# A change to a kernel

A Trainium2 kernel in raw Bass. Each change is traced through the code before it is run; then its result is given, and at the end why.

## The inputs

From the reference program:

~~~python
kernel_name = 'mk_flamingo_gated_d2_seqx_r8_0cca89'
~~~

The reference program's inputs, by name, type and shape:

~~~text
x: float32 [2, 512, 128]
ctx_1024: float32 [2, 32, 128]
mask_Bx1xSxS2_bk1: bool [2, 1, 512, 32]
g_xattn: float32 [2]
g_ffn: float32 [2]
L0_xattn_Wq: float32 [128, 128]
L0_xattn_bq: float32 [128]
L0_xattn_Wk: float32 [128, 128]
L0_xattn_bk: float32 [128]
L0_xattn_Wv: float32 [128, 128]
L0_xattn_bv: float32 [128]
L0_xattn_Wo: float32 [128, 128]
L0_xattn_bo: float32 [128]
L0_ffn_gamma1: float32 [128]
L0_ffn_Wq: float32 [128, 128]
L0_ffn_bq: float32 [128]
L0_ffn_Wdown: float32 [128, 64]
L0_ffn_bdown: float32 [64]
L0_ffn_Wup: float32 [64, 256]
L0_ffn_bup: float32 [256]
L0_ffn_Wo: float32 [128, 128]
L0_ffn_bo: float32 [128]
L0_ffn_gamma2: float32 [128]
L0_ffn_Wg: float32 [128, 8]
L0_ffn_bg: float32 [8]
L0_ffn_We: float32 [8, 128, 128]
L1_xattn_Wq: float32 [128, 128]
L1_xattn_bq: float32 [128]
L1_xattn_Wk: float32 [128, 128]
L1_xattn_bk: float32 [128]
L1_xattn_Wv: float32 [128, 128]
L1_xattn_bv: float32 [128]
L1_xattn_Wo: float32 [128, 128]
L1_xattn_bo: float32 [128]
L1_ffn_Wr: float32 [128, 64]
L1_ffn_br: float32 [64]
L1_ffn_Wup: float32 [64, 128, 32]
L1_ffn_bup: float32 [64, 32]
L1_ffn_Wgate: float32 [64, 128, 32]
L1_ffn_bgate: float32 [64, 32]
L1_ffn_Wdown: float32 [64, 32, 128]
L1_ffn_bdown: float32 [64, 128]
~~~

## The kernel

This version passes the check below. Parts that the changes do not touch are left out, as marked.

~~~python
from contextlib import ExitStack
import concourse.bass as bass
from concourse import mybir
ALU = mybir.AluOpType
ACT = mybir.ActivationFunctionType
AX = mybir.AxisListType
F32 = mybir.dt.float32
F32R = mybir.dt.float32r
U8 = mybir.dt.uint8
def at_least(eng, sem, value):
    if value > 0:
        eng.wait_ge(sem, value)
class Steps:
    def __init__(self, eng, sem):
        self.eng, self.sem, self.n = eng, sem, 0
    def mark(self, ins):
        ins.then_inc(self.sem, 1)
        self.n += 1
        return self.n
    def wait(self, n=None):
        self.eng.wait_ge(self.sem, self.n if n is None else n)
def gated_layers(nc, a, out):
    B, S, D = a["x"].shape
# ... lines 24 to 26 left out
    T = B * S
    P = 128
    NT = T // P
    TB = S // P
    L = a["L0_ffn_Wdown"].shape[1]
    E0 = a["L0_ffn_We"].shape[0]
    E1, _, EH = a["L1_ffn_Wup"].shape
    G = 64
    NG = T // G
    BUDGET = NG * 16
    NC = E1 * EH // P
# ... lines 38 to 41 left out
    SC = float(HD) ** -0.5
    HALF = T // 2
    GH = HALF // G
    assert P == D and B == 2 and HALF == S == 512 and 2 * E1 == P and H * C == 512
    with ExitStack() as ctx:
        def sb(name, shape, dt=F32):
            return ctx.enter_context(nc.sbuf_tensor(name, shape, dt))
        def bank(name):
            return ctx.enter_context(nc.psum_tensor(name, [P, 512], F32))
        def sem(name):
            return ctx.enter_context(nc.semaphore(name))
        def before(name, shape, dt=F32):
# ... lines 54 to 60 left out
        brow = sb("brow", [P, 8 * D + E0 + E1])
# ... lines 62 to 71 left out
        wr = sb("wr", [P, E1])
        w_up_gate = sb("w_up_gate", [P, 2, E1, EH])
        wup, wgate = w_up_gate[:, 0], w_up_gate[:, 1]
        wdn = sb("wdn", [P, NC, D])
        bdn = sb("bdn", [P, 2, D])
        bug_in = sb("bug_in", [2 * NC, P])
        bug = sb("bug", [P, 2, NC])
        ident = sb("ident", [P, P])
        row0 = sb("row0", [P, P])
        headmask = sb("headmask", [P, H])
        jmask = sb("jmask", [P, CH])
        eps = sb("eps", [P, 3])
        neg = sb("neg", [P, 1])
# ... lines 85 to 95 stand in the diff
        hg_high = sb("hg_high", [P, NC // 2, T])
        assert 2 * 2 * H * H * HD == NC // 2 * T
        hg_low = sb("hg_low", [P, NC // 2, T])
        early = hg_low[:, :, :].rearrange("p c t -> p (c t)")
        def hidden_values(c, b):
            return (hg_low, hg_high)[c // (NC // 2)][:, c % (NC // 2), b * HALF:(b + 1) * HALF]
        taken = [0]
        def shared(*dims):
            n = 1
            for d in dims:
                n *= d
            part = early[:, taken[0]:taken[0] + n]
# ... lines 108 to 110 left out
            return part.rearrange(f"p ({' '.join(names)}) -> p {' '.join(names)}", **dict(zip(names, dims)))
# ... lines 112 to 115 left out
        w_in = [shared(4, D) for _ in (0, 1)]
        kblk = [shared(B, H, C) for _ in (0, 1)]
# ... lines 118 to 156 left out
        grec = sb("grec", [P, NT])
        rmx = sb("rmx", [P, NT])
        rex = sb("rex", [P, 2, E1])
        rsum = sb("rsum", [P, NT])
        rrec = sb("rrec", [P, NT])
        rsc = sb("rsc", [P, TB, 2, E1])
        rT = sb("rT", [P, HALF])
        sorts = sb("sorts", [P, 2, HALF])
        sort = [sorts[:, i, :] for i in (0, 1)]
        gs = sb("gs", [P, GH])
# ... lines 167 to 173 stand in the diff
        cum = sb("cum", [P, HALF])
        eq = sb("eq", [P, HALF])
        fs = sb("fs", [P, HALF])
        silu = sb("silu", [P, 4, HALF])
        e = (e0, silu[:, 0:2, :])
        eT = (eT0, silu[:, 2:4, :])
        gsb = sb("gsb", [P, 3, HALF])
        FLAGS = 6
        larger = gsb[:, :, :].rearrange("p a t -> p (a t)").bitcast(mybir.dt.bfloat16).rearrange("p (k t) -> p k t", k=FLAGS)
        split_scores = sb("split_scores", [P, 2, HALF], F32R)
        fsr = sb("fsr", [P, 2, HALF], F32R)
        hgate = allgs[:, :].rearrange("p (e d) -> p e d", e=E0)
# ... lines 186 to 189 left out
        diag = fT[:, :].rearrange("p (c q) -> p c q", c=GH)
        res = allgs[:, :].rearrange("p (t d) -> p t d", t=NT)
        pTA, pTB, pS0, pS1, pE0, pE1, pO, pW = [bank(n) for n in ("pTA", "pTB", "pS0", "pS1", "pE0", "pE1", "pO", "pW")]
        pS, pE = (pS0, pS1), (pE0, pE1)
        BC = (pS0, pS1, pTA, pTB)
# ... lines 195 to 215 left out
        vec_steps = sem("vec_steps")
# ... lines 217 to 252 left out
        den_ps = sem("den_ps")
        up_ps = sem("up_ps")
        gate_ps = sem("gate_ps")
        silu_done = sem("silu_done")
        hg_done = sem("hg_done")
        rT_low = sem("rT_low")
        compared = sem("compared")
        counted = sem("counted")
        mask_done = sem("mask_done")
# ... lines 262 to 267 stand in the diff
        h_done = sem("h_done")
        down_used = sem("down_used")
        res_done = sem("res_done")
        BO0, BOF, BO1, BV0, BV1, BQKV = (i * D for i in range(6))
        BG = BQKV + 3 * D
        BR = BG + E0
        ORDER = {
            "tensor": """
                AY0 SV0 AQ0 SU0+1 AY1 AS0 AQ1+1 AY2 AS1 SU2 AT0 AQ2 SU4 AV0 SU5 AY3 AS2 AO0 AT1 AP0 AQ3 AV1 AT2 AO1+1 AP1
# ... lines 277 to 309 left out
        SPARE = {(word[:2], int(word[2:])): int(n) for word, _, n in ORDER["tensor"] if n}
        ORDER = {engine: [(word[:2], int(word[2:])) for word, _, _ in words] for engine, words in ORDER.items()}
# ... lines 312 to 314 left out
        for group, steps_in in IN_BANK.items():
            names = ("S0", "S1") if group == "S" else (group,)
            for k, step in enumerate(s for s in ORDER["tensor"] if s[0] in steps_in.split()):
# ... lines 318 to 322 left out
        bank_of = dict(score_bank, TA=pTA, TB=pTB, E=pE0, O=pO, W=pW)
        spare_values = ones[:, 0:256].bitcast(mybir.dt.bfloat16)
# ... lines 325 to 332 left out
        UNITS = [(c, b) for c in range(NC) for b in range(2)]
        SORT = []
        k = 2
        while k <= HALF:
# ... lines 337 to 342 left out
        MERGE = [(HALF, HALF // 2), (HALF, HALF // 4), (HALF, HALF // 8)]
        assert MERGE[-1][1] == G
        block = ctx.enter_context(nc.Block())
        @block.sync
        def _(sp):
# ... lines 348 to 378 left out
            for i, w in enumerate(("bup", "bgate")):
                sp.dma_start(bug_in[i * NC:(i + 1) * NC, :],
                             a["L1_ffn_" + w].rearrange("(c j) h -> c (j h)", j=EC)).then_inc(ld_bug, 16)
            for name, at, n in (("L0_ffn_bq", BQKV, D), ("L0_ffn_bo", BOF, D), ("L0_ffn_bg", BG, E0),
                                ("L1_xattn_bo", BO1, D), ("L1_ffn_br", BR, E1)):
                sp.dma_start(brow[0:1, at:at + n], row(name)).then_inc(ld_rows[2], 16)
# ... lines 385 to 391 left out
            for b in range(2):
                sp.dma_start(bdn[b * E1:(b + 1) * E1, b, :], a["L1_ffn_bdown"]).then_inc(ld_up, 16)
# ... lines 394 to 399 left out
        def _(pool):
            steps = Steps(pool, pool_steps)
            def mask_from(tile, value, *selects):
                steps.mark(nc.gpsimd.memset(tile, value))
                for op, fill, base, pattern, mult in selects:
                    steps.wait()
                    steps.mark(nc.gpsimd.affine_select(out=tile, in_=tile, compare_op=op, fill=fill, base=base,
                                                       pattern=pattern, channel_multiplier=mult))
            mask_from(ident[:, :], 0.0, (ALU.not_equal, 1.0, 0, [[-1, P]], 1))
            steps.wait()
            nc.gpsimd.memset(neg[:, :], -1e9).then_inc(consts, 1)
            mask_from(row0[:, :], 0.0, (ALU.not_equal, 1.0, 0, [[0, P]], 1))
            mask_from(jmask[:, :], 1.0, (ALU.is_ge, 0.0, 0, [[-C, CH]], 1),
                      (ALU.is_ge, 0.0, C - 1, [[C, CH]], -1))
            mask_from(headmask[:, :], 1.0, (ALU.is_ge, 0.0, 0, [[-HD, H]], 1),
                      (ALU.is_ge, 0.0, HD - 1, [[HD, H]], -1))
            steps.wait()
            nc.gpsimd.memset(ones[:, :], 1.0).then_inc(consts, 1)
            def block_keys(l):
                pool.wait_ge(kT_done[l], 1)
                for b in range(B):
                    nc.gpsimd.tensor_tensor(
                        kblk[l][:, b, :, :],
                        kT[l][:, b * C:(b + 1) * C].unsqueeze(1).to_broadcast([P, H, C]),
                        headmask[:, :].unsqueeze(2).to_broadcast([P, H, C]), ALU.mult).then_inc(kblk_done, 1)
            block_keys(0)
            mask_from(swap[:, :], 0.0, (ALU.not_equal, 1.0, E1, [[-1, P]], 1), (ALU.not_equal, 1.0, -E1, [[-1, P]], 1))
            mask_from(samehalf[:, :].rearrange("p (b e) -> p b e", b=2), 1.0,
                      (ALU.is_ge, 0.0, 0, [[-E1, 2], [0, E1]], 1), (ALU.is_ge, 0.0, E1 - 1, [[E1, 2], [0, E1]], -1))
            mask_from(low2high[:, :].rearrange("p (b e) -> p b e", b=2), 1.0,
                      (ALU.is_ge, 0.0, E1 - 1, [[0, 2], [0, E1]], -1), (ALU.is_ge, 0.0, -1, [[1, 2], [0, E1]], 0))
            mask_from(upto[:, :], 1.0, (ALU.is_ge, 0.0, 0, [[1, P]], -1))
            steps.wait()
# ... lines 433 to 441 stand in the diff
                pool.wait_ge(ld_ffn0, 16 * 10)
                nc.gpsimd.tensor_scalar(wqkv[:, 0:D], fq_in[:, :], gam[:, 0:1], None, ALU.mult).then_inc(scaled0, 1)
                nc.gpsimd.tensor_scalar(wg[:, :], wg[:, :], gam[:, 1:2], None, ALU.mult).then_inc(scaled0, 1)
                we2 = we[:, :, :].rearrange("p e f -> p (e f)")
                pool.wait_ge(tg_done, 1)
                nc.gpsimd.tensor_scalar(we2, we2, gam[:, 1:2], tg[:, 2:3], ALU.mult, ALU.mult).then_inc(scaled0, 1)
            def normalise_b(t):
                pool.wait_ge(rstd_done[1], t + 1)
                nc.gpsimd.tensor_scalar(yAB[:, t, :], x[:, t, :], mv[:, NT + t, 0:1], ustd[:, t:t + 1],
                                        ALU.subtract, ALU.mult).then_inc(yB_done, 1)
            def mul_qk(t):
# ... lines 453 to 456 left out
                nc.gpsimd.tensor_tensor(prod[:, t % 2, :].rearrange("p (h g d) -> p h g d", h=H, g=H),
                                        q.unsqueeze(2).to_broadcast([P, H, H, HD]),
                                        k.unsqueeze(1).to_broadcast([P, H, H, HD]), ALU.mult).then_inc(mulqk, 1)
            def mul_av(t):
# ... lines 461 to 464 left out
                nc.gpsimd.tensor_tensor(prov[:, t % 2, :].rearrange("p (h d g) -> p h d g", h=H, d=HD),
                                        w.unsqueeze(2).to_broadcast([P, H, HD, H]),
                                        v.unsqueeze(1).to_broadcast([P, H, HD, H]), ALU.mult).then_inc(mulav, 1)
            def normalise_c(t):
# ... lines 469 to 471 left out
                nc.gpsimd.tensor_scalar(yC[:, t % 2, :], x[:, t, :], mv[:, n, 0:1], rstd[:, n:n + 1],
                                        ALU.subtract, ALU.mult).then_inc(yC_done, 1)
            for step, t in ORDER["gpsimd"]:
                {"SC": scale_weights, "KB": lambda _: block_keys(1), "BN": normalise_b, "BQ": mul_qk, "BA": mul_av,
# ... lines 476 to 478 left out
            for part in range(2):
                steps.wait()
                ins = nc.gpsimd.affine_select(out=spread_of, in_=spread_of.bitcast(F32), compare_op=ALU.not_equal, fill=1.0,
                                              base=-E1 * part, pattern=[[-EC, NC], [-1, EC], [0, EH]], channel_multiplier=1)
                if part == 0:
# ... lines 484 to 486 left out
            nc.gpsimd.tensor_tensor(split_scores[:, 1, :], rT[:, :], split_scores[:, 0, :].bitcast(F32),
                                    ALU.subtract).then_inc(rT_low, 1)
            pool.wait_ge(mask_done, 1)
            pool.wait_ge(fs_done, 2)
            nc.gpsimd.tensor_tensor(fs[:, :], gt[:, :], rT[:, :], ALU.mult).then_inc(fs_whole, 1)
        @block.scalar
        def _(act):
# ... lines 494 to 496 left out
            for i, g in enumerate(("g_xattn", "g_ffn")):
# ... lines 498 to 502 left out
            for name, at in (("L0_xattn_bv", BV0), ("L0_xattn_bo", BO0)):
                act.dma_start(brow[0:1, at:at + D], a[name].rearrange("(a n) -> a n", a=1)).then_inc(ld_rows[0], 16)
# ... lines 505 to 507 left out
            def setup0():
                act.wait_ge(setup_ps, 3)
                nc.scalar.activation(wT[0][:, 0, :], pE[0][:, 0:D], ACT.Copy).then_inc(wT_done, 1)
                nc.scalar.activation(wT[0][:, 2:4, :].rearrange("p i n -> p (i n)"), pE[0][:, D:3 * D],
                                     ACT.Copy).then_inc(wT_done, 1)
# ... lines 513 to 515 left out
            def weights_ready(k):
                in_bank(act, "SU", k)
                if k == 0:
                    nc.scalar.activation(wT[1][:, 0:3, :].rearrange("p i n -> p (i n)"), pTB[:, P:P + 3 * D],
                                         ACT.Copy).then_inc(emptied["TB"], 1)
                elif k == 1:
                    steps.mark(nc.scalar.activation(wT[1][:, 3, :], pTB[:, P:2 * P], ACT.Copy))
                    act.wait_ge(ld_b[1], 32)
                    steps.mark(nc.scalar.mul(bqs[:, 1:2], bcol[:, 2:3], SC))
                    nc.scalar.activation(bug[:, :, :].rearrange("p i c -> p (i c)"), pTB[:, 2 * P:2 * P + 2 * NC],
                                         ACT.Copy).then_inc(emptied["TB"], 1)
                elif k == 2:
                    nc.scalar.activation(kT[1][:, :], pTB[:, P:P + B * C], ACT.Identity, bias=bcol[:, 3:4]).then_inc(kT_done[1], 1)
                    nc.scalar.activation(wdT[:, :], pTB[0:L, 2 * P:2 * P + D], ACT.Copy).then_inc(emptied["TB"], 1)
                elif k == 4:
                    kv = pTB[:, P:P + 2 * D].rearrange("p (g k d) -> p k g d", g=H, k=2)
                    steps.mark(nc.scalar.activation(wqkv[:, D:2 * D].rearrange("p (g d) -> p g d", g=H), kv[:, 0], ACT.Copy,
                                                    scale=gam[:, 0:1]))
                    nc.scalar.activation(wqkv[:, 2 * D:3 * D].rearrange("p (d g) -> p g d", g=H), kv[:, 1], ACT.Copy,
                                         scale=gam[:, 0:1]).then_inc(emptied["TB"], 1)
            def rstd_of(stage, t):
                n = stage * NT + t
                act.wait_ge(stats[stage], t + 1)
                logs = steps.mark(nc.scalar.activation(lnv[:, n:n + 1], mv[:, n, 1:2], ACT.Ln, bias=eps[:, 0:1]))
                steps.wait(logs)
                nc.scalar.activation(rstd[:, n:n + 1], lnv[:, n:n + 1], ACT.Exp, scale=-0.5).then_inc(rstd_done[stage], 1)
            def scales_b(t):
# ... lines 543 to 547 left out
                nc.scalar.activation(ustd[:, t:t + 1], lnu[:, t:t + 1], ACT.Exp, scale=-0.5).then_inc(rstd_done[1], 1)
# ... lines 549 to 551 left out
                nc.scalar.activation(ratio[:, t:t + 1], lnu[:, t:t + 1], ACT.Exp, bias=half_ln[:, t:t + 1],
                                     scale=0.5).then_inc(ratio_done, 1)
            def copy_yT(stage, t):
# ... lines 555 to 561 left out
                nc.scalar.activation(dst, pTA[:, 0:P], ACT.Copy).then_inc(emptied["TA"], 1)
            def copy_q(l, t):
                in_bank(act, ("AQ", "CQ")[l], t)
                in_bank(act, ("AS", "CS")[l], t - 2)
                nc.scalar.activation(qT[:, l, t % 2, :], pTA[:, 256:256 + P], ACT.Identity,
                                     bias=bqs[:, l:l + 1], scale=SC).then_inc(emptied["TA"], 1)
# ... lines 568 to 570 left out
            def copy_eT(l, t):
                in_bank(act, ("AT", "CT")[l], t)
                in_bank(act, ("AV", "CV")[l], t - 2)
                nc.scalar.activation(eT[l][:, t % 2, :], pE0[:, :], ACT.Copy).then_inc(emptied["E"], 1)
            def copy_oT(stage, t):
                in_bank(act, "ABC"[stage] + "O", t)
                in_bank(act, "ABC"[stage] + "P", t - 2)
                nc.scalar.activation(oT[:, stage, t % 2, :], pTB[:, 0:P], ACT.Copy).then_inc(emptied["TB"], 1)
            def copy_qkv(t):
                in_bank(act, "BK", t)
                at_least(act, mulav, t - 3)
                nc.scalar.activation(qkv[:, t % 4, :], score_bank[place["BK", t]][:, 0:3 * D],
                                     ACT.Copy).then_inc(emptied[place["BK", t]], 1)
            def head_exponentials(t):
# ... lines 585 to 587 left out
                nc.scalar.activation(eB[:, t % 2, :], sB[:, t % 2, :], ACT.Exp, scale=SC).then_inc(eB_done, 1)
            def normalise_h2(t):
                act.wait_ge(xp_copied, t + 1)
                steps.mark(nc.scalar.activation(sq[:, :], xp[:, t % 2, :], ACT.Square, accum_out=ssq[:, t:t + 1]))
                steps.wait()
                steps.mark(nc.scalar.activation(lns[:, t:t + 1], ssq[:, t:t + 1], ACT.Ln, bias=eps[:, 2:3], scale=1.0 / D))
                steps.wait()
                steps.mark(nc.scalar.activation(rms[:, t:t + 1], lns[:, t:t + 1], ACT.Exp, scale=-0.5))
                steps.wait()
                in_bank(act, "BT", t - 2)
                nc.scalar.activation(h2[:, t % 2, :], xp[:, t % 2, :], ACT.Copy, scale=rms[:, t:t + 1]).then_inc(h2_done, 1)
            def copy_h2T(t):
                in_bank(act, "BT", t)
                in_bank(act, "BL", t - 1)
                nc.scalar.activation(h2T[:, :], pTB[:, P:2 * P], ACT.Copy).then_inc(emptied["TB"], 1)
            def gate_exponentials(t):
                act.wait_ge(gmx_done, t + 1)
                nc.scalar.activation(gex[:, t % 2, :], pW[:, 256:256 + E0], ACT.Exp, bias=gmx[:, t:t + 1],
                                     accum_out=gsum[:, t:t + 1]).then_inc(emptied["W"], 1)
            def gate_inputs(half, t):
                read_out(act, "BL", t)
                in_bank(act, ("BX", "BZ")[half], t - 1)
                for k in range(half * E0 // 2, (half + 1) * E0 // 2):
                    ins = nc.scalar.activation(hgate[:, k, :], h2[:, t % 2, :], ACT.Copy, scale=gex[:, t % 2, k:k + 1])
                ins.then_inc(hgate_done[half], 1)
            def copy_hgT(half, t):
                in_bank(act, ("BX", "BZ")[half], t)
                in_bank(act, "BM", t - 1)
                nc.scalar.activation(hgateT[:, half * 512:(half + 1) * 512], pE0[:, :], ACT.Copy).then_inc(emptied["E"], 1)
            def router_exponentials(t):
                act.wait_ge(rmx_done, t + 1)
                at_least(act, rsc_done, t - 1)
                nc.scalar.activation(rex[:, t % 2, :], score_bank[place["DL", t]][:, 0:E1], ACT.Exp, bias=rmx[:, t:t + 1],
                                     accum_out=rsum[:, t:t + 1]).then_inc(emptied[place["DL", t]], 1)
            def rest_of_rstd(_):
# ... lines 623 to 634 left out
                 "BH": normalise_h2, "BT": copy_h2T, "BL": gate_exponentials,
                 "BF": lambda t: gate_inputs(0, t), "BG": lambda t: gate_inputs(1, t),
                 "BX": lambda t: copy_hgT(0, t), "BZ": lambda t: copy_hgT(1, t), "BM": lambda t: rstd_of(2, t),
                 "CY": lambda t: copy_yT(2, t), "CQ": lambda t: copy_q(1, t), "CS": lambda t: exponentials(1, t),
                 "CT": lambda t: copy_eT(1, t), "CO": lambda t: copy_oT(2, t), "CP": lambda t: rstd_of(3, t),
                 "DY": lambda t: copy_yT(3, t), "DL": router_exponentials}[step](t)
            act.wait_ge(rT_ps, 1)
            nc.scalar.activation(rT[:, :], pTB[:, :], ACT.Copy).then_inc(rT_done, 1)
            nc.scalar.activation(split_scores[:, 0, :], pTB[:, :], ACT.Copy).then_inc(rT_done, 1)
            for u, (c, b) in enumerate(UNITS):
# ... lines 645 to 653 stand in the diff
            transpose = nc.tensor.transpose
            def bias(dst, row):
                mm(dst, row0[:, :], row, start=True, stop=False)
            def values(l, b, dst):
                at = (BV0, BV1)[l]
                bias(dst, brow[:, at:at + D])
                return mm(dst, ctx4[:, b, :, :].rearrange("p j k -> p (j k)"), wT[l][:, 2, :], start=False, stop=True)
            pe.wait_ge(consts, 1)
            pe.wait_ge(ld_ctx, 16)
            transpose(pO[:, 0:B * C], ctx_in[:, :], ident[0:B * C, 0:B * C]).then_inc(setup_ps, 1)
            pe.wait_ge(ld_w[0][0], 16)
            transpose(pE1[:, 0:D], w_in[0][:, 1, :], ident[:, :]).then_inc(setup_ps, 1)
# ... lines 666 to 668 left out
            for k, i in enumerate((0, 2, 3)):
                m = transpose(pE0[:, k * D:(k + 1) * D], w_in[0][:, i, :], ident[:, :])
            m.then_inc(setup_ps, 1)
            mm(pTA[:, 0:B * C], wT[0][:, 1, :], ctxT[:, :]).then_inc(setup_ps, 1)
            def keep_busy(step, t):
                if (step, t) in SPARE:
                    bank_free(pe, step, t)
                    for _ in range(SPARE[step, t]):
                        mm(bank_of[place[step, t]][:, :], spare_values[:, 0:P], spare_values)
            def values0(_):
# ... lines 679 to 681 left out
                values(0, 0, pW[:, 0:D])
                values(0, 1, pW[:, D:2 * D]).then_inc(filled["W"], 1)
            def weights_ready(k):
                bank_free(pe, "SU", k)
                if k == 0:
                    pe.wait_ge(ld_w[1][0], 16)
                    pe.wait_ge(ld_w[1][1], 48)
                    for i in range(3):
                        m = transpose(pTB[:, P + i * D:P + (i + 1) * D], w_in[1][:, i, :], ident[:, :])
                elif k == 1:
                    pe.wait_ge(ld_bug, 32)
                    transpose(pTB[:, P:2 * P], w_in[1][:, 3, :], ident[:, :])
                    m = transpose(pTB[:, 2 * P:2 * P + 2 * NC], bug_in[:, :], ident[0:2 * NC, 0:2 * NC])
                elif k == 2:
                    read_out(pe, "SU", 0)
                    pe.wait_ge(ld_ffn0, 16 * 10)
                    mm(pTB[:, P:P + B * C], wT[1][:, 1, :], ctxT[:, :])
                    m = transpose(pTB[0:L, 2 * P:2 * P + D], fdown_in[:, :], ident[:, :])
                elif k == 3:
                    read_out(pe, "SU", 0)
                    pe.wait_ge(ld_rows[1], 16)
                    values(1, 0, pTB[:, P:P + D])
                    m = values(1, 1, pTB[:, P + D:P + 2 * D])
                elif k == 4:
                    read_out(pe, "SU", 2)
                    m = mm(pTB[:, P:P + 2 * D], wdT[:, :], fup_in[:, :])
                elif k == 5:
                    pe.wait_ge(ld_ffn0, 16 * 10)
                    m = mm(pTB[0:1, P:P + 2 * D], bdown_col[:, :], fup_in[:, :])
                m.then_inc(filled["TB"], 1)
            def transpose_y(stage, t):
# ... lines 713 to 717 left out
                transpose(pTA[:, 0:P], src, ident[:, :]).then_inc(filled["TA"], 1)
            def queries(l, t):
# ... lines 720 to 728 left out
                mm(pTA[:, 256:256 + P], wT[l][:, 0, :], yT[:, 2 * l, t % 2, :]).then_inc(filled["TA"], 1)
            def scores(l, t):
# ... lines 731 to 734 left out
                mm(score_bank[place[s + "S", t]][:, :], qT[:, l, t % 2, :],
                   kblk[l][:, b, :, :].rearrange("p h k -> p (h k)")).then_inc(filled[place[s + "S", t]], 1)
            def transpose_e(l, t):
# ... lines 738 to 741 left out
                for c in range(HC):
                    m = transpose(pE0[:, c * P:(c + 1) * P], e[l][:, t % 2, c * P:(c + 1) * P], ident[:, :])
                m.then_inc(filled["E"], 1)
            def attend(l, t):
# ... lines 746 to 751 left out
                for c in range(HC):
                    m = mm(pO[:, c * w9:(c + 1) * w9], eT[l][:, t % 2, c * P:(c + 1) * P],
                           vblk[l][:, b, c, :, :].rearrange("p j d -> p (j d)"))
                m.then_inc(filled["O"], 1)
            def transpose_o(stage, t):
# ... lines 757 to 761 left out
                transpose(pTB[:, 0:P], o[:, stage, t % 2, :], ident[:, :]).then_inc(filled["TB"], 1)
            def project_o(stage, t):
# ... lines 764 to 767 left out
                at = (BO0, BOF, BO1)[stage]
                w = (wT[0][:, 3, :], fo[:, :], wT[1][:, 3, :])[stage]
                bias(pW[:, 0:D], brow[:, at:at + D])
                read_out(pe, step + "O", t)
                mm(pW[:, 0:D], oT[:, stage, t % 2, :], w, start=False, stop=True).then_inc(filled["W"], 1)
            def heads_qkv(t):
                bank = score_bank[place["BK", t]]
# ... lines 775 to 778 left out
                bias(bank[:, 0:3 * D], brow[:, BQKV:BQKV + 3 * D])
# ... lines 780 to 783 left out
                mm(bank[:, 0:3 * D], yT[:, 1, t % 2, :], wqkv[:, :], start=False, stop=True).then_inc(filled[place["BK", t]], 1)
            def transpose_h2(t):
                pe.wait_ge(h2_done, t + 1)
                bank_free(pe, "BT", t)
                transpose(pTB[:, P:2 * P], h2[:, t % 2, :], ident[:, :]).then_inc(filled["TB"], 1)
            def gate_logits(t):
                bank_free(pe, "BL", t)
                bias(pW[:, 256:256 + E0], brow[:, BG:BG + E0])
                read_out(pe, "BT", t)
                mm(pW[:, 256:256 + E0], h2T[:, :], wg[:, :], start=False, stop=True).then_inc(filled["W"], 1)
            def transpose_gated(half, t):
                pe.wait_ge(hgate_done[half], t + 1)
                bank_free(pe, ("BX", "BZ")[half], t)
                for k in range(E0 // 2):
                    m = transpose(pE0[:, k * P:(k + 1) * P], hgate[:, half * E0 // 2 + k, :], ident[:, :])
                m.then_inc(filled["E"], 1)
            def experts(t):
# ... lines 801 to 803 left out
                for k in range(E0):
                    m = mm(pO[:, P:2 * P], hgateT[:, k * P:(k + 1) * P], we[:, k, :], start=k == 0, stop=k == E0 - 1)
                m.then_inc(filled["O"], 1)
            def router(t):
                bank = score_bank[place["DL", t]]
                bank_free(pe, "DL", t)
                bias(bank[:, 0:E1], brow[:, BR:BR + E1])
# ... lines 811 to 813 left out
                mm(bank[:, 0:E1], yTD[:, t * P:(t + 1) * P], wr[:, :], start=False, stop=True).then_inc(filled[place["DL", t]], 1)
# ... lines 815 to 827 left out
            def transpose_scores():
                pe.wait_ge(rsc_done, NT)
                for j in range(TB):
                    m = transpose(pTB[:, j * P:(j + 1) * P], rsc[:, j, :, :].rearrange("p b e -> p (b e)"), ident[:, :])
                m.then_inc(rT_ps, 1)
            def hidden_product(dst, c, which, b):
                weights = (wup, wgate)[which][:, c * EC:(c + 1) * EC, :].rearrange("p j h -> p (j h)")
                return mm(dst, weights, yTD[:, b * HALF:(b + 1) * HALF])
            pe.wait_ge(ld_up, 16 * 5)
            for name, count in uses.items():
                pe.wait_ge(emptied[name], count)
            pe.wait_ge(oB_done, NT)
            pe.wait_ge(xp_copied, NT)
            pe.wait_ge(xp_done, NT)
            for u, (c, b) in enumerate(UNITS):
                at_least(pe, silu_done, u - 1)
                hidden_product(pS[b][:, :], c, 0, b).then_inc(up_ps, 1)
                if u == 0:
# ... lines 846 to 856 stand in the diff
                for k in range(TB):
                    c = f // GH * TB + k
# ... lines 859 to 882 stand in the diff
                if c == 0:
                    pe.wait_ge(fs_done, 2 * (b + 1))
                mm(BC[u % 4][:, :], sel[:, c, :], fsr[:, b, :]).then_inc(bc_ps, 1)
            for u in range(4):
                spread(u)
            for u, (c, b) in enumerate(TAIL):
                if u + 4 < len(TAIL):
                    spread(u + 4)
                if u == 5:
                    pe.wait_ge(fs_whole, 1)
                    for j in range(TB):
                        m = mm(pO[:, 2 * j:2 * j + 2], fs[:, j * P:(j + 1) * P], halfcol[:, :])
                    m.then_inc(den_ps, 1)
                pe.wait_ge(h_done, u + 1)
                for j in range(TB):
                    tokens = slice(j * P, (j + 1) * P)
                    if c == NC - 1:
                        mm(pE[b][:, tokens], fs[:, tokens], bdn[:, b, :], start=False, stop=False)
                    m = mm(pE[b][:, tokens], hidden_values(c, b)[:, tokens], wdn[:, c, :],
# ... lines 902 to 904 left out
        def _(dve):
# ... lines 906 to 908 left out
            for k, val in enumerate((1e-5, 1e-11, 1e-6)):
                v.memset(eps[:, k:k + 1], val).then_inc(eps_set, 1)
            v.memset(bdn[E1:P, 0, :], 0.0).then_inc(bdn_zero, 1)
            v.memset(bdn[0:E1, 1, :], 0.0).then_inc(bdn_zero, 1)
            def masked_values(l, b, src):
                vv = src.rearrange("p (c j d) -> p c j d", c=HC, j=CH)
                v.tensor_copy(vblk[l][:, b, :, :, HD], jmask[:, :].unsqueeze(1).to_broadcast([P, HC, CH]))
                v.tensor_tensor(vblk[l][:, b, :, :, 0:HD], vv,
                                jmask[:, :].unsqueeze(1).unsqueeze(3).to_broadcast([P, HC, CH, HD]),
                                ALU.mult).then_inc(vblk_done, 1)
            def setup0():
                dve.wait_ge(setup_ps, 1)
                v.tensor_copy(ctxT[:, :], pO[:, 0:B * C]).then_inc(ctx_done, 1)
                v.tensor_copy(ctx4[:, :, :, :], pO[:, 0:B * C].rearrange("p (b k) -> p b k", b=B).unsqueeze(2)
                              .to_broadcast([P, B, CH, C])).then_inc(ctx_done, 1)
                dve.wait_ge(setup_ps, 2)
                v.tensor_copy(wT[0][:, 1, :], pE[1][:, 0:D]).then_inc(wk_done, 1)
            def weights_ready(k):
                in_bank(dve, "SU", k)
                if k == 3:
                    for b in range(B):
                        masked_values(1, b, pTB[:, P + b * D:P + (b + 1) * D])
                    dve.wait_ge(vblk_done, 4)
                    v.memset(scale3[:, 0, 0:1], 0.0).then_inc(emptied["TB"], 1)
                elif k == 5:
                    kvp = pTB[0:1, P:P + 2 * D].rearrange("p (g k d) -> p k g d", g=H, k=2)
                    kvb = bup_row[:, :].rearrange("p (g k d) -> p k g d", g=H, k=2)
                    dve.wait_ge(ld_ffn0, 16 * 10)
                    steps.mark(v.tensor_tensor(brow[0:1, BQKV + D:BQKV + 2 * D].rearrange("p (g d) -> p g d", g=H),
                                               kvp[:, 0], kvb[:, 0], ALU.add))
                    steps.wait()
                    v.tensor_tensor(brow[0:1, BQKV + 2 * D:BQKV + 3 * D].rearrange("p (d g) -> p g d", g=H),
                                    kvp[:, 1], kvb[:, 1], ALU.add).then_inc(emptied["TB"], 1)
            def values0(_):
                dve.wait_ge(consts, 2)
                in_bank(dve, "SV", 0)
                for b in range(B):
                    masked_values(0, b, pW[:, b * D:(b + 1) * D])
# ... lines 947 to 949 left out
            def statistics(stage, *tiles):
# ... lines 951 to 953 left out
                for k, t in enumerate(tiles):
                    steps.wait(first + k)
                    v.bn_aggr(mv[:, stage * NT + t, :], st6[:, stage * NT + t, :]).then_inc(stats[stage], 1)
            def normalise(stage, t):
# ... lines 958 to 962 left out
                v.tensor_scalar(dst, x[:, t, :], mv[:, n, 0:1], rstd[:, n:n + 1],
                                ALU.subtract, ALU.mult).then_inc((yA_done, None, None, yD_done)[stage], 1)
            def rest_of_statistics(_):
                dve.wait_ge(ld_x[1], 16)
                statistics(0, *range(TB, NT))
            def rest_of_normalise(_):
                for t in range(TB, NT):
                    normalise(0, t)
            def shifted_scores(l, t):
                s = "AC"[l]
                bank = place[s + "S", t]
                s3 = score_bank[bank][:, :].rearrange("p (h k) -> p h k", h=H)
                in_bank(dve, s + "S", t)
                if l == 1:
                    if t == 0:
                        dve.wait_ge(ld_mask, 16)
                    steps.mark(v.copy_predicated(s3, maskt[:, t, :].unsqueeze(1).to_broadcast([P, H, C]),
                                                 neg[:, :].unsqueeze(2).to_broadcast([P, H, C])))
# ... lines 981 to 984 left out
                v.tensor_tensor(e[l][:, t % 2, :].rearrange("p (h k) -> p h k", h=H), s3,
                                mx[:, 2 * l, t % 2, :].unsqueeze(2).to_broadcast([P, H, C]),
                                ALU.subtract).then_inc(emptied[bank], 1)
            def attended(l, t):
# ... lines 989 to 999 left out
                v.tensor_tensor(o[:, stage, t % 2, :].rearrange("p (h d) -> p h d", h=H), o9[:, :, 0:HD],
                                rec[:, stage, t % 2, :].unsqueeze(2).to_broadcast([P, H, HD]),
                                ALU.mult).then_inc(emptied["O"], 1)
            def attention_added(l, t):
                s = "AC"[l]
                in_bank(dve, s + "P", t)
                v.scalar_tensor_tensor(out=x[:, t, :], in0=pW[:, 0:D], scalar=tg[:, l:l + 1], in1=x[:, t, :],
                                       op0=ALU.mult, op1=ALU.add).then_inc(emptied["W"], 1)
                read_out(dve, s + "P", t)
                statistics(2 * l + 1, t)
            def head_scores(t):
                dve.wait_ge(mulqk, t + 1)
                at_least(dve, sB_done, t)
                v.tensor_reduce(score_ps, prod[:, t % 2, :].rearrange("p (s d) -> p s d", d=HD),
                                AX.X, ALU.add).then_inc(redqk, 1)
# ... lines 1015 to 1022 left out
            def head_sums(t):
                dve.wait_ge(eB_done, t + 1)
                v.tensor_reduce(den[:, 1, t % 2, :], eB[:, t % 2, :].rearrange("p (h g) -> p h g", h=H),
                                AX.X, ALU.add).then_inc(sumB, 1)
# ... lines 1027 to 1029 left out
            def head_values(t):
                dve.wait_ge(mulav, t + 1)
                at_least(dve, oB_done, t)
                v.tensor_reduce(oraw, prov[:, t % 2, :].rearrange("p (s g) -> p s g", g=H),
                                AX.X, ALU.add).then_inc(redav, 1)
# ... lines 1035 to 1037 left out
                v.tensor_tensor(o[:, 1, t % 2, :].rearrange("p (h d) -> p h d", h=H),
                                oraw.rearrange("p (h d) -> p h d", h=H),
                                rec[:, 1, t % 2, :].unsqueeze(2).to_broadcast([P, H, HD]),
                                ALU.mult).then_inc(oB_done, 1)
            def heads_added(t):
# ... lines 1043 to 1047 left out
                v.scalar_tensor_tensor(out=xp_ps, in0=yAB[:, t, :], scalar=ratio[:, t:t + 1], in1=pW[:, 0:D],
                                       op0=ALU.mult, op1=ALU.add).then_inc(emptied["W"], 1)
# ... lines 1050 to 1052 left out
                v.scalar_tensor_tensor(out=x[:, t, :], in0=xp_ps, scalar=tg[:, 2:3], in1=x[:, t, :],
                                       op0=ALU.mult, op1=ALU.add).then_inc(xp_done, 1)
            def gate_maximum(t):
                in_bank(dve, "BL", t)
                v.tensor_reduce(gmx[:, t:t + 1], pW[:, 256:256 + E0], AX.X, ALU.max, negate=True).then_inc(gmx_done, 1)
            def experts_added(t):
# ... lines 1059 to 1063 left out
                v.scalar_tensor_tensor(out=x[:, t, :], in0=pO[:, P:2 * P], scalar=grec[:, t:t + 1], in1=x[:, t, :],
                                       op0=ALU.mult, op1=ALU.add).then_inc(emptied["O"], 1)
                read_out(dve, "BM", t)
                statistics(2, t)
            def router_maximum(t):
                in_bank(dve, "DL", t)
                v.tensor_reduce(rmx[:, t:t + 1], score_bank[place["DL", t]][:, 0:E1], AX.X, ALU.max,
                                negate=True).then_inc(rmx_done, 1)
            def router_scores(t):
# ... lines 1073 to 1075 left out
                v.tensor_scalar(rsc[:, t % TB, t // TB, :], rex[:, t % 2, :], rrec[:, t:t + 1], None,
                                ALU.mult).then_inc(rsc_done, 1)
# ... lines 1078 to 1082 left out
            v.tensor_scalar(kT[0][:, :], pTA[:, 0:B * C], bcol[:, 1:2], None, ALU.add).then_inc(kT_done[0], 1)
# ... lines 1084 to 1110 left out
            def hidden_units(first, last):
                for u in range(first, last):
                    c, b = UNITS[u]
                    dve.wait_ge(gate_ps, u + 1)
                    dve.wait_ge(silu_done, u + 1)
                    v.scalar_tensor_tensor(out=hidden_values(c, b), in0=pE[b][:, :], scalar=bug[:, 1, c:c + 1],
                                           in1=silu[:, u % 4, :], op0=ALU.add, op1=ALU.mult).then_inc(hg_done, 1)
            src = rT
            stage_no = 0
            units = 0
            for k, j in SORT:
# ... lines 1122 to 1124 left out
                due = max(0, min(len(UNITS), (stage_no - 2) * len(UNITS) // (len(SORT) - 2)))
# ... lines 1126 to 1128 left out
            lo, hi = slice(0, E1), slice(E1, P)
# ... lines 1130 to 1133 left out
            steps.mark(v.tensor_tensor(dst[lo, :], src[lo, :], other[lo, ::-1], ALU.max))
            steps.mark(v.tensor_tensor(dst[hi, :], src[hi, :], other[hi, ::-1], ALU.min))
            src = dst
            stage_no += 1
            steps.wait()
            for k, j in MERGE:
                exchange(src, sort[stage_no % 2], k, j)
                src = sort[stage_no % 2]
                stage_no += 1
                steps.wait()
# ... lines 1144 to 1158 stand in the diff
            dve.wait_ge(counted, 2 * GH)
            steps.mark(v.tensor_copy(count, pE0[:, 0:GH]))
            steps.wait()
# ... lines 1162 to 1200 stand in the diff
                of = slice(b * E1, (b + 1) * E1)
                for part in range(2):
                    v.tensor_tensor(fsr[part * E1:(part + 1) * E1, b, :], gt[of, :],
                                    split_scores[of, part, :].bitcast(F32), ALU.mult).then_inc(fs_done, 1)
            chosen_scores(0)
            dve.wait_ge(hg_done, len(UNITS))
            def results(b):
                dve.wait_ge(down_used, NC * (b + 1))
                for j in range(TB):
                    t = b * TB + j
                    v.scalar_tensor_tensor(out=res[:, t, :], in0=pE[b][:, j * P:(j + 1) * P],
                                           scalar=rden[:, b, j:j + 1], in1=x[:, t, :],
                                           op0=ALU.mult, op1=ALU.add).then_inc(res_done, 1)
            for u, (c, b) in enumerate(TAIL):
                dve.wait_ge(bc_ps, u + 1)
                part = hidden_values(c, b)
                v.tensor_tensor(part, BC[u % 4][:, :], part, ALU.mult).then_inc(h_done, 1)
                if u == 4:
                    chosen_scores(1)
                if u == 9:
                    dve.wait_ge(den_ps, 1)
                    steps.mark(v.tensor_scalar(rden[:, :, :], pO[:, 0:2 * TB].rearrange("p (j b) -> p b j", b=2),
                                               1e-6, None, ALU.add))
# ... lines 1224 to 1226 left out
                    steps.mark(v.tensor_scalar(rden[:, :, :], scale3[:, :, :], tg[:, 3:4], None, ALU.mult))
# ... lines 1228 to 1246 left out
~~~

## The check

Each version is built for the chip and then run in the instruction-level simulator with its race detector on. The run must end, and the outputs must be finite and agree with the reference within bounds. A version can fail by a data race, a semaphore race, a deadlock, NaN or inf, wrong values, a read of memory that it has not written, or a refusal by the build. The simulator fills memory that was never written with NaN and refuses most reads of bytes that still belong to an earlier tile.

## Change 1, to the kernel above

~~~diff
--- before.py
+++ after.py
@@ -85,11 +85,12 @@
         ones = sb("ones", [P, 512])
         swap = sb("swap", [P, P])
         pair = sb("pair", [P, P])
-        swap_high = sb("swap_high", [P, P])
+        pair_eq = sb("pair_eq", [P, P])
+        less = sb("less", [P, HALF])
         one_bf = sb("one_bf", [P, 1], mybir.dt.bfloat16)
-        samehalf = sb("samehalf", [P, P])
-        low2high = sb("low2high", [P, P])
-        upto = sb("upto", [P, P])
+        samehalf = sb("samehalf", [P, P], mybir.dt.bfloat16)
+        low2high = sb("low2high", [P, P], mybir.dt.bfloat16)
+        upto = sb("upto", [P, P], mybir.dt.bfloat16)
         sel = sb("sel", [P, NC, P], F32R)
         halfcol = sb("halfcol", [P, 2])
         products = before("products", [P, 2, 2, H * H * HD])
@@ -167,7 +168,7 @@
         gmin = sb("gmin", [P, GH])
         allgs = sb("allgs", [P, 2 * HALF])
         small = sb("small", [P, 16, GH])
-        lmax = sb("lmax", [1, 4])
+        tied = sb("tied", [P, 2, GH], mybir.dt.bfloat16)
         st2 = sb("st2", [P, 8])
         gt = sb("gt", [P, HALF])
         other = gt
@@ -262,6 +263,9 @@
         fs_whole = sem("fs_whole")
         pick_vec = sem("pick_vec")
         pick_ps = sem("pick_ps")
+        diag_done = sem("diag_done")
+        allgs_ps = sem("allgs_ps")
+        compared_thr = sem("compared_thr")
         allgs_done = sem("allgs_done")
         fs_done = sem("fs_done")
         bc_ps = sem("bc_ps")
@@ -433,9 +437,10 @@
             steps.mark(nc.gpsimd.tensor_tensor(upto[:, :], upto[:, :], samehalf[:, :], ALU.mult))
             steps.wait()
             steps.mark(nc.gpsimd.tensor_tensor(upto[:, :], upto[:, :], samehalf[:, :], ALU.subtract))
-            mask_from(pair[:, :], 0.0, (ALU.not_equal, 1.0, 0, [[-1, P]], 1), (ALU.not_equal, 1.0, E1, [[-1, P]], 1),
-                      (ALU.not_equal, 1.0, -E1, [[-1, P]], 1))
-            mask_from(swap_high[:, :], 0.0, (ALU.not_equal, 1.0, E1, [[-1, P]], 1))
+            mask_from(pair[:, :], 0.0, (ALU.not_equal, -0.5, 0, [[-1, P]], 1), (ALU.not_equal, -0.5, E1, [[-1, P]], 1),
+                      (ALU.not_equal, -0.5, -E1, [[-1, P]], 1))
+            mask_from(pair_eq[:, :], 0.0, (ALU.not_equal, -0.5, 0, [[-1, P]], 1), (ALU.not_equal, 0.5, E1, [[-1, P]], 1),
+                      (ALU.not_equal, -0.5, -E1, [[-1, P]], 1))
             nc.gpsimd.memset(one_bf[:, :], 1.0)
             mask_from(halfcol[:, :], 1.0, (ALU.is_ge, 0.0, 0, [[-E1, 2]], 1), (ALU.is_ge, 0.0, E1 - 1, [[E1, 2]], -1))
             def scale_weights(_):
@@ -645,9 +650,12 @@
                 act.wait_ge(up_ps, u + 1)
                 at_least(act, hg_done, u - 3)
                 nc.scalar.activation(silu[:, u % 4, :], pS[b][:, :], ACT.Silu, bias=bug[:, 0, c:c + 1]).then_inc(silu_done, 1)
-            for b in range(2):
-                act.wait_ge(pick_ps, b + 1)
-                nc.scalar.activation(allgs[:, b * HALF:(b + 1) * HALF], (pTA, pTB)[b][:, :], ACT.Copy).then_inc(allgs_done, 1)
+            for part, (bank, at, n) in enumerate(((pTA, 0, 256), (pW, 256, 256), (pTB, 512, 512))):
+                act.wait_ge(allgs_ps, part + 1)
+                nc.scalar.activation(allgs[:, at:at + n], bank[:, 0:n], ACT.Copy).then_inc(allgs_done, 1)
+            act.wait_ge(pick_vec, 4)
+            nc.scalar.activation(less[:, :], rT[:, :], ACT.Sign, bias=st2[:, 6:7], scale=-1.0,
+                                 accum_out=st2[:, 4:5]).then_inc(compared_thr, 1)
         @block.tensor
         def _(pe):
             mm = nc.tensor.matmul
@@ -846,11 +854,16 @@
                     transpose_scores()
                 at_least(pe, hg_done, u - 1)
                 hidden_product(pE[b][:, :], c, 1, b).then_inc(gate_ps, 1)
+            def keep_warm(n, columns=HALF):
+                for _ in range(n):
+                    mm(pS[0][:, 0:columns], spare_values[:, 0:P], spare_values[:, 0:columns])
+            pe.wait_ge(silu_done, len(UNITS))
+            keep_warm(30)
             pe.wait_ge(rT_done, 2)
             dg = diag.rearrange("p c q -> p (c q)")
-            for b in range(2):
-                pe.wait_ge(pick_vec, b + 1)
-                mm((pTA, pTB)[b][:, :], ones[:, 0:P], dg[:, b * HALF:(b + 1) * HALF]).then_inc(pick_ps, 1)
+            for part, (bank, at, n) in enumerate(((pTA, 0, 256), (pW, 256, 256), (pTB, 512, 512))):
+                pe.wait_ge(diag_done, part + 1)
+                mm(bank[:, 0:n], ones[:, 0:P], dg[:, at:at + n]).then_inc(allgs_ps, 1)
             pe.wait_ge(hg_done, len(UNITS))
             for f in range(2 * GH):
                 pe.wait_ge(compared, f + 1)
@@ -859,24 +872,29 @@
                     m = mm(pE0[:, c:c + 1], larger[:, f % FLAGS, k * P:(k + 1) * P], one_bf[:, :],
                            start=f == 0 and k == 0, stop=f == 2 * GH - 1 and k == TB - 1)
                 m.then_inc(counted, 1)
-            pe.wait_ge(pick_vec, 3)
-            transpose(pO[0:1, 0:P], st2[:, 0:1], ident[:, :]).then_inc(pick_ps, 1)
-            pe.wait_ge(pick_vec, 4)
-            mm(pO[:, 256:257], ones[0:1, 0:P], lmax[0:1, 0:1]).then_inc(pick_ps, 1)
-            pe.wait_ge(pick_vec, 5)
-            tie, incl = small[:, 2, :], small[:, 3, :]
+                keep_warm(1, 3 * P)
+            keep_warm(2)
+            pe.wait_ge(pick_vec, 1)
+            mm(pO[:, 0:P], ones[:, 0:P], eq[:, 0:P]).then_inc(pick_ps, 1)
+            keep_warm(2)
+            pe.wait_ge(pick_vec, 2)
+            tie, incl = tied[:, 0, :], tied[:, 1, :]
             mm(pW[:, 0:GH], upto[:, :], tie, start=True, stop=False)
             mm(pW[:, 0:GH], samehalf[:, :], incl, start=False, stop=False)
             mm(pW[:, 0:GH], low2high[:, :], incl[:, GH - 1:GH].to_broadcast([P, GH]), start=False, stop=True).then_inc(pick_ps, 1)
-            pe.wait_ge(pick_vec, 6)
-            mm(pO[:, 0:2], swap[:, :], st2[:, 2:4]).then_inc(pick_ps, 1)
-            pe.wait_ge(pick_vec, 7)
+            keep_warm(4)
+            pe.wait_ge(pick_vec, 3)
+            mm(pO[:, 256:258], swap[:, :], st2[:, 2:4]).then_inc(pick_ps, 1)
+            keep_warm(6)
+            pe.wait_ge(pick_vec, 5)
+            pe.wait_ge(compared_thr, 1)
             mm(pW[:, 0:1], pair[:, :], st2[:, 4:5], start=True, stop=False)
-            mm(pW[:, 0:1], swap_high[:, :], st2[:, 5:6], start=False, stop=True).then_inc(pick_ps, 1)
+            mm(pW[:, 0:1], pair_eq[:, :], st2[:, 5:6], start=False, stop=True).then_inc(pick_ps, 1)
+            keep_warm(15)
             pe.wait_ge(silu_done, len(UNITS))
             pe.wait_ge(hg_done, len(UNITS))
             pe.wait_ge(sel_done, 1)
-            pe.wait_ge(allgs_done, 2)
+            pe.wait_ge(allgs_done, 3)
             def spread(u):
                 c, b = TAIL[u]
                 at_least(pe, h_done, u - 3)
@@ -1144,15 +1162,16 @@
             groups = src[:, :].rearrange("p (c g) -> p c g", g=G)
             steps.mark(v.tensor_reduce(gs[:, :], groups, AX.X, ALU.add))
             steps.wait()
-            for b in range(2):
-                c = slice(b * TB, (b + 1) * TB)
-                v.tensor_tensor(diag[:, c, :], gs[:, c].unsqueeze(2).to_broadcast([P, TB, P]),
-                                ident[:, :].unsqueeze(1).to_broadcast([P, TB, P]), ALU.mult).then_inc(pick_vec, 1)
+            for c in (slice(0, 2), slice(2, 4), slice(4, 8)):
+                n = c.stop - c.start
+                v.tensor_tensor(diag[:, c, :], gs[:, c].unsqueeze(2).to_broadcast([P, n, P]),
+                                ident[:, :].unsqueeze(1).to_broadcast([P, n, P]), ALU.mult).then_inc(diag_done, 1)
             steps.mark(v.tensor_reduce(gmin[:, :], groups, AX.X, ALU.min))
-            count, cand, tie, incl, key, unpicked, gsel = (small[:, k, :] for k in range(7))
+            count, cand, key, unpicked, gsel = (small[:, k, :] for k in range(5))
+            tie, incl = tied[:, 0, :], tied[:, 1, :]
             for f in range(2 * GH):
                 b, c = divmod(f, GH)
-                dve.wait_ge(allgs_done, b + 1)
+                dve.wait_ge(allgs_done, b + 2)
                 at_least(dve, counted, f - FLAGS + 1)
                 v.tensor_scalar(larger[:, f % FLAGS, :], allgs[:, b * HALF:(b + 1) * HALF], gs[:, c:c + 1], None,
                                 ALU.is_lt).then_inc(compared, 1)
@@ -1162,39 +1181,42 @@
             steps.mark(v.scalar_tensor_tensor(out=cand, in0=count, scalar=float(BUDGET), in1=count,
                                               op0=ALU.is_lt, op1=ALU.mult))
             steps.wait()
-            v.tensor_reduce(st2[:, 0:1], cand, AX.X, ALU.max).then_inc(pick_vec, 1)
+            steps.mark(v.tensor_reduce(st2[:, 0:1], cand, AX.X, ALU.max))
+            steps.wait()
+            v.tensor_scalar(eq[:, 0:P], ident[:, :], st2[:, 0:1], None, ALU.mult).then_inc(pick_vec, 1)
+            dve.wait_ge(pick_ps, 1)
+            steps.mark(v.tensor_reduce(st2[:, 1:2], pO[:, 0:P], AX.X, ALU.max))
+            steps.wait()
+            steps.mark(v.tensor_scalar(tie, count, st2[:, 1:2], None, ALU.is_equal))
+            steps.wait()
+            v.tensor_tensor_scan(incl, ones[:, 0:GH], tie, 0.0, ALU.mult, ALU.add).then_inc(pick_vec, 1)
+            dve.wait_ge(pick_ps, 2)
+            steps.mark(v.scalar_tensor_tensor(out=key, in0=pW[:, 0:GH], scalar=-1.0, in1=tie, op0=ALU.add, op1=ALU.mult))
+            steps.wait()
+            steps.mark(v.tensor_tensor(key, key, count, ALU.add))
+            steps.wait()
+            steps.mark(v.tensor_scalar(unpicked, key, float(BUDGET), None, ALU.is_ge, ALU.add, accum_out=st2[:, 3:4]))
+            steps.wait()
+            steps.mark(v.scalar_tensor_tensor(out=gsel, in0=unpicked, scalar=2.0, in1=gmin[:, :], op0=ALU.mult, op1=ALU.max))
+            steps.wait()
+            v.tensor_reduce(st2[:, 2:3], gsel, AX.X, ALU.min).then_inc(pick_vec, 1)
             dve.wait_ge(pick_ps, 3)
-            v.tensor_reduce(lmax[0:1, 0:1], pO[0:1, 0:P], AX.X, ALU.max).then_inc(pick_vec, 1)
+            thr, room, need = st2[:, 6:7], st2[:, 7:8], st2[:, 1:2]
+            v.tensor_tensor(thr, pO[:, 256:257], st2[:, 2:3], ALU.min).then_inc(pick_vec, 1)
+            dve.wait_ge(pick_vec, 4)
+            v.tensor_scalar(eq[:, :], rT[:, :], thr, None, ALU.is_equal, ALU.add, accum_out=st2[:, 5:6]).then_inc(pick_vec, 1)
+            steps.mark(v.tensor_scalar(room, pO[:, 257:258], st2[:, 3:4], -float(G), ALU.add, ALU.mult))
+            dve.wait_ge(pick_vec, 5)
+            steps.mark(v.tensor_tensor_scan(cum[:, :], ones[:, :], eq[:, :], -float(NG * G) + HALF, ALU.mult, ALU.add))
             dve.wait_ge(pick_ps, 4)
-            steps.mark(v.tensor_scalar(tie, count, pO[:, 256:257], None, ALU.is_equal))
-            steps.wait()
-            v.tensor_tensor_scan(incl, ones[:, 0:GH], tie, 0.0, ALU.mult, ALU.add).then_inc(pick_vec, 1)
-            dve.wait_ge(pick_ps, 5)
-            steps.mark(v.scalar_tensor_tensor(out=key, in0=pW[:, 0:GH], scalar=-1.0, in1=tie, op0=ALU.add, op1=ALU.mult))
-            steps.wait()
-            steps.mark(v.tensor_tensor(key, key, count, ALU.add))
-            steps.wait()
-            steps.mark(v.tensor_scalar(unpicked, key, float(BUDGET), None, ALU.is_ge, ALU.add, accum_out=st2[:, 3:4]))
-            steps.wait()
-            steps.mark(v.scalar_tensor_tensor(out=gsel, in0=unpicked, scalar=2.0, in1=gmin[:, :], op0=ALU.mult, op1=ALU.max))
-            steps.wait()
-            v.tensor_reduce(st2[:, 2:3], gsel, AX.X, ALU.min).then_inc(pick_vec, 1)
-            dve.wait_ge(pick_ps, 6)
-            thr, room, need = st2[:, 6:7], st2[:, 7:8], st2[:, 1:2]
-            steps.mark(v.tensor_tensor(thr, pO[:, 0:1], st2[:, 2:3], ALU.min))
-            steps.mark(v.tensor_scalar(room, pO[:, 1:2], st2[:, 3:4], -float(G), ALU.add, ALU.mult))
-            steps.wait()
-            steps.mark(v.tensor_scalar(eq[:, :], rT[:, :], thr, None, ALU.is_equal, ALU.add, accum_out=st2[:, 5:6]))
-            v.tensor_scalar(gt[:, :], rT[:, :], thr, None, ALU.is_gt, ALU.add, accum_out=st2[:, 4:5]).then_inc(pick_vec, 1)
-            steps.wait()
-            steps.mark(v.tensor_tensor_scan(cum[:, :], ones[:, :], eq[:, :], -float(NG * G), ALU.mult, ALU.add))
-            dve.wait_ge(pick_ps, 7)
             steps.mark(v.tensor_tensor(need, room, pW[:, 0:1], ALU.subtract))
             steps.wait()
             steps.mark(v.scalar_tensor_tensor(out=eq[:, :], in0=cum[:, :], scalar=need, in1=eq[:, :],
                                               op0=ALU.is_le, op1=ALU.mult))
             steps.wait()
-            v.tensor_tensor(gt[:, :], gt[:, :], eq[:, :], ALU.add).then_inc(mask_done, 1)
+            dve.wait_ge(compared_thr, 1)
+            v.scalar_tensor_tensor(out=gt[:, :], in0=less[:, :], scalar=-1.0, in1=eq[:, :], op0=ALU.mult,
+                                   op1=ALU.max).then_inc(mask_done, 1)
             dve.wait_ge(mask_done, 1)
             dve.wait_ge(rT_low, 1)
             def chosen_scores(b):
~~~

### Trace

1. Hunks in order.
 - `swap_high` goes. `pair_eq` and `less` [P,512] arrive, and `samehalf`, `low2high`, `upto` become bf16.
 - `lmax` goes and `tied` bf16 [P,2,8] arrives.
 - New semaphores: `diag_done`, `allgs_ps`, `compared_thr`.
 - Pool masks: `pair` holds -0.5, and `pair_eq` holds -0.5/+0.5.
 - Scalar: `allgs` is copied in three parts from pTA, pW and pTB, then a Sign activation writes `less` with an accumulator in `st2[:,4:5]`.
 - Tensor: `keep_warm` into pS0, three diag products, a ones product over `eq[:,0:P]`, and renumbered `pick_*` waits.
 - Vector: three diag slices, new `small`/`tied` names, a rewritten pick sequence and a final max.

2. Diag parts. DVE slices c = 0:2, 2:4, 4:8 are columns 0:256, 256:512, 512:1024 of `dg`, matching (0,256), (256,256), (512,512). The widest output is 512 fp32, one bank. Vector loop: b=0 waits `allgs_done` 2 (columns 0:512), and b=1 waits 3 (all). Correct.

3. Does pW collide? Its earlier users are waited through `emptied` counts before the hidden products. The next PE write, `mm(pW[:, 0:GH], ...)`, follows `pick_vec` 2. DVE reached that only after `allgs_done` 3, so ACT has finished reading pW. pTB is rewritten only after `rT_done` 2, when both ACT copies of it have completed. These are ordered.

4. `keep_warm` writes pS0. ACT Silu reads pS0, and `pe.wait_ge(silu_done, len(UNITS))` precedes the first filler. The later user of pS0 is `spread(0)`, on PE itself, before DVE reads it. Columns: `spare_values` is 256 fp32 words seen as 512 bf16, so 512 and 384 both fit. Its halves are 0 and 1.0, both finite. Could the filler in the counting loop harm the open group in pE0? It is a different bank, and the zero region of a first matmul is one bank, so no.

5. Does the added PE wait on `silu_done` deadlock? ACT's Silu needs `up_ps` and `hg_done`. DVE's hidden units need `gate_ps` and `silu_done`. All PE products are issued by then, so the wait is met.

6. Maximum across partitions. `eq[:,0:P]` is ident times `st2[:,0]`. The ones product gives each row all 128 candidates, and the max goes to `st2[:,1:2]`. PE waits `pick_vec` 1, and DVE waits `pick_ps` 1 before reading pO. The later overwrite of `eq` follows. The tie test reads `st2[:,1:2]` after `steps.wait()`.

7. bf16 operands. `tie` and `incl` hold 0..8, and `upto` holds 0/-1, all exact. Each of the three products has both sides bf16. `tied` is written by DVE before `pick_vec` 2. `tie` is marked and waited before the scan.

8. Arithmetic. Sign(thr - rT) summed is S = less - gt. Since less + eq + gt = 512, gt = 256 - eq/2 - S/2. Over both halves this is 512 - 0.5·(S sums) - 0.5·(eq sums). `pair_eq` at j=p+64 is +0.5 = -0.5 + 1, which reproduces the removed `swap_high`. The missing +512 makes `need` 512 larger, and `cum` starts at -1024+512, also 512 larger. The comparison is unchanged. Final mask max(-less, eq): greater gives 1, equal gives the eq mask, smaller gives max(-1,0)=0. Correct.

9. ACT's Sign reads `st2[:,6:7]` after `pick_vec` 4, which thr's instruction raises. DVE waits `pick_vec` 4 before using thr. PE waits both `pick_vec` 5 and `compared_thr` before columns 5 and 4. DVE waits `compared_thr` before `less`.

10. The last part of the DVE sequence, instruction by instruction:
 - thr, raises `pick_vec` to 4; wait 4.
 - `eq`, raises it to 5.
 - `steps.mark(... room ...)`, writing `st2[:,7:8]` and raising only `vec_steps`.
 - `dve.wait_ge(pick_vec, 5)`: the increment of `eq`, issued before `room`.
 - `cum` scan, marked.
 - `dve.wait_ge(pick_ps, 4)`.
 - `steps.mark(v.tensor_tensor(need, room, pW[:, 0:1], ALU.subtract))`, reading `st2[:,7:8]`.

11. Which wait orders the write of `room` before the read in `need`? `pick_vec` 5 covers `eq` only. `pick_ps` 4 comes from PE, which waited on `pick_vec` 5 and `compared_thr`. ACT raised the latter after `pick_vec` 4. Neither chain includes `room`. The first `steps.wait()` after `room` stands after `need`. The removed code had `steps.mark(room)` followed by `steps.wait()` before `eq`, and that wait went with the rewrite.

12. Does queue order close it? The Trainium skill, in the VectorE page's DRAIN warning, says the pipeline flush does not make a same-engine read-after-write safe, and that a semaphore or one intervening DVE op removed the stale reads it measured. The `cum` scan does intervene, so silicon may well return the right value. That is a timing observation, however, and not a semaphore ordering between the two accesses. A detector working from semaphores finds none.

13. Correction to a possible reading of step 10: `cum` itself is safe. It is read only after the `steps.wait()` behind `need`, which also covers `room`, but too late for `need`. `gmin` is covered by the many later `steps.wait()` calls. `st2[:,3:4]` was marked and waited before `room` reads it.

14. Remaining places. On Pool, each new mask's selects follow `steps.wait()`. `pO[:,257:258]`, read by `room`, is rewritten by no one before `mask_done`. Space grows by about 1.3 KiB per partition; the total cannot be formed.

15. Forecast. The algebra, banks and cross-engine waits hold. The one access pair that nothing orders is DVE's write of `st2[:,7:8]` and DVE's read of it in `need`. It is present on every schedule, so a data race is expected to be reported first. The remaining doubt is whether the intervening scan is accepted as ordering.

Verdict before the run: it fails with a data race (chance of passing: 17 in 100).

### Result

The version failed with a data race.

~~~text
RaceCondition: Single-core race (core 0)
READ(st2) without proper synchronization with prior op WRITE(st2) which is DVE instruction #494, but this READ is only synchronized with DVE instructions through #493.
Prior Instruction I-3913 : DVE TensorScalarPtr out=[dt.float32@st2_set+7:[[8, 128], [1, 1]]] in=[dt.float32@pO_set+257:[[512, 128], [1, 1]], dt.float32@st2_set+3:[[8, 128], [1, 1]], -64] op0=AluOpType.add reverse0=False op1=AluOpType.mult reverse1=False apply_transpose=False is_tensor_scalar_addr=False is_scalar_tensor_tensor=False is_tensor_tensor_scan=False negate_second_output=False  update:S[vec_steps]++1
Current Instruction I-3917 : DVE TensorTensor wait:S[pick_ps]>=4 out=[dt.float32@st2_set+1:[[8, 128], [1, 1]]] in=[dt.float32@st2_set+7:[[8, 128], [1, 1]], dt.float32@pW_set:[[512, 128], [1, 1]]] op=AluOpType.subtract  update:S[vec_steps]++1
~~~

## Trying a fix

Step 11 found it: the message's WRITE, #494, is `room` into `st2+7`, raising `vec_steps`; the READ is `need`, covered only through #493, `eq`, by `pick_vec` 5. One `steps.wait()` before `need` supplies the missing order and leaves the scan free to start after `eq`.

~~~diff
--- before.py
+++ after.py
@@ -1210,4 +1210,5 @@
             steps.mark(v.tensor_tensor_scan(cum[:, :], ones[:, :], eq[:, :], -float(NG * G) + HALF, ALU.mult, ALU.add))
             dve.wait_ge(pick_ps, 4)
+            steps.wait()
             steps.mark(v.tensor_tensor(need, room, pW[:, 0:1], ALU.subtract))
             steps.wait()
~~~

The wait counts both marked writes, `room` and `cum`, before `need` reads `st2[:, 7:8]`. Both precede it on DVE and neither depends on `need`, so no cycle arises, and no space or mark count changes. The rest of the sequence has its waits as printed. What could remain is a value error, since the first run stopped before any output was compared, or a race in the shorter tail. Chance of passing: 89 in 100.

The patched version passed the check.

The patched version passed, so the added `steps.wait()` closes the reported pair, and no second fault showed; the result is the checker's, as nothing was run on a chip. The patch cures the fault for the check. The wait counts `cum` as well as `room`, which is more than the reported pair needs. Directly after `room` the wait would count `room` without `cum`. No hunk was tested alone.

## Why change 1 failed

The deciding rule is that a same-engine read-after-write on DVE needs an explicit drain or a wait that covers the writer, by its own increment or by that of a later compute instruction on the same engine; the race detector enforces it. Before the change, one `steps.wait()` directly followed `room` and a second stood before the scan.

For the chip, the Trainium skill's VectorE page says one intervening DVE op removed the stale reads it measured, and a 512-element scan intervenes here.

On a chip. Only the checker objects to this; by the code and the pages no harm to the result on a chip follows (not run).

The trace in hindsight. The forecast was right, and step 11 decided it; the order in step 10 holds too. The result settles the doubt left in step 15: the detector does not accept the intervening scan as ordering. The patched version, which differs by one wait, also supports steps 2 to 9 on the banks, the three-part copies and the shifted count of 512, within the simulator and for all hunks together.

To carry over. When a rewritten DVE sequence replaces step waits with waits on another semaphore, check for each marked write that some wait before its reader covers that write's own increment or that of a later DVE compute instruction. An intervening DVE compute instruction that no wait covers does not count for the detector.
